# Renaming of semaphores and helpers, removal of unused tensors, and tighter sizing of the small statistics tiles in the two-layer GNN kernel

A Trainium2 kernel in raw Bass, reviewed for correctness before it was run.

## The reference

~~~python
import numpy as np
import jax
import jax.numpy as jnp
def _softmax(x, axis=-1):
    return jax.nn.softmax(x, axis=axis)
def _gelu(x):
    return jax.nn.gelu(x, approximate=True)
def _silu(x):
    return jax.nn.silu(x)
def _sigmoid(x):
    return jax.nn.sigmoid(x)
def _layernorm(x, axis=-1, eps=1e-05):
    m = jnp.mean(x, axis=axis, keepdims=True)
    v = jnp.var(x, axis=axis, keepdims=True)
    return (x - m) / jnp.sqrt(v + eps)
def _scatter_add(tgt, idx, src, axis=0):
    return tgt.at[idx].add(src)
def _segment_sum(src, seg, n):
    return jax.ops.segment_sum(src, seg, n)
kernel_name = 'mk_gnn_preln_d2_gnn_r8_71c7cb'
def setup_inputs(seed: int=0):
    np.random.seed(seed)
    _w = jnp.asarray
    def _rec_inputs():
        import jax
        import jax.numpy as jnp
        _gk = jax.random.key(seed)
        x = -0.0002928 + 1 * jax.random.normal(jax.random.fold_in(_gk, 1), (1024, 512), jnp.float32)
        src = jax.random.randint(jax.random.fold_in(_gk, 2), (16384,), 0, 1024, jnp.int32)
        dst = jnp.minimum((1024 * jax.random.uniform(jax.random.fold_in(_gk, 3), (16384,)) ** 2.0).astype(jnp.int32), 8191)
        _o = jnp.argsort(dst, stable=True)
        src = src[_o]
        dst = dst[_o]
        return (x, src, dst)
    x, src, dst = _rec_inputs()
    def _L0_gnn_setup():
        import jax, jax.numpy as jnp
        import numpy as np
        NEG = -1000000.0
        key = jax.random.key(seed)
        ks = jax.random.split(key, 8)
        N, D_IN, D_Q, D_K, E = (1024, 512, 512, 512, 32768)
        s = 1.0 / np.sqrt(D_IN)
        return {'x': jax.random.normal(ks[0], (N, D_IN), dtype=jnp.float32), 'edge_index': jax.random.randint(ks[1], (2, E), 0, N, dtype=jnp.int64), 'Wq': jax.random.normal(ks[2], (D_IN, D_Q), dtype=jnp.float32) * s, 'bq': jax.random.normal(ks[3], (D_Q,), dtype=jnp.float32) * 0.01, 'Wk': jax.random.normal(ks[4], (D_IN, D_K), dtype=jnp.float32) * s, 'bk': jax.random.normal(ks[5], (D_K,), dtype=jnp.float32) * 0.01, 'Wv': jax.random.normal(ks[6], (D_IN, D_K), dtype=jnp.float32) * s, 'bv': jax.random.normal(ks[7], (D_K,), dtype=jnp.float32) * 0.01}
    _L0_gnn_all = _L0_gnn_setup()
    _L0_gnn_in = {k: v for k, v in _L0_gnn_all.items() if k in ('Wq', 'bq', 'Wk', 'bk', 'Wv', 'bv')}
    del _L0_gnn_all
    def _L1_gnn_setup():
        import jax, jax.numpy as jnp
        import numpy as np
        N = 1250
        E = 20000
        IN_C = 512
        HID = 512
        OUT_C = 512
        BN_EPS = 1e-05
        key = jax.random.key(seed)
        ks = jax.random.split(key, 8)
        x = jax.random.normal(ks[0], (N, IN_C), dtype=jnp.float32)
        src = jax.random.randint(ks[1], (E,), 0, N)
        off = jax.random.randint(ks[2], (E,), 1, N)
        dst = (src + off) % N
        edge_index = jnp.stack([src, dst]).astype(jnp.int64)
        W1 = jax.random.normal(ks[3], (IN_C, HID), dtype=jnp.float32) * (1.0 / np.sqrt(IN_C))
        b1 = jnp.zeros((HID,), dtype=jnp.float32)
        gamma = jnp.ones((HID,), dtype=jnp.float32)
        beta = jnp.zeros((HID,), dtype=jnp.float32)
        W2 = jax.random.normal(ks[4], (HID, OUT_C), dtype=jnp.float32) * (1.0 / np.sqrt(HID))
        b2 = jnp.zeros((OUT_C,), dtype=jnp.float32)
        return {'x': x, 'W1': W1, 'b1': b1, 'gamma': gamma, 'beta': beta, 'W2': W2, 'b2': b2, 'edge_index': edge_index}
    _L1_gnn_all = _L1_gnn_setup()
    _L1_gnn_in = {k: v for k, v in _L1_gnn_all.items() if k in ('W1', 'b1', 'gamma', 'beta', 'W2', 'b2')}
    del _L1_gnn_all
    return {'x': x, 'src': src, 'dst': dst, 'L0_gnn_Wq': _L0_gnn_in['Wq'], 'L0_gnn_bq': _L0_gnn_in['bq'], 'L0_gnn_Wk': _L0_gnn_in['Wk'], 'L0_gnn_bk': _L0_gnn_in['bk'], 'L0_gnn_Wv': _L0_gnn_in['Wv'], 'L0_gnn_bv': _L0_gnn_in['bv'], 'L1_gnn_W1': _L1_gnn_in['W1'], 'L1_gnn_b1': _L1_gnn_in['b1'], 'L1_gnn_gamma': _L1_gnn_in['gamma'], 'L1_gnn_beta': _L1_gnn_in['beta'], 'L1_gnn_W2': _L1_gnn_in['W2'], 'L1_gnn_b2': _L1_gnn_in['b2']}
def reference(x, src, dst, L0_gnn_Wq, L0_gnn_bq, L0_gnn_Wk, L0_gnn_bk, L0_gnn_Wv, L0_gnn_bv, L1_gnn_W1, L1_gnn_b1, L1_gnn_gamma, L1_gnn_beta, L1_gnn_W2, L1_gnn_b2):
    import jax
    import jax.numpy as jnp
    def _L0_gnn_ref(x, edge_index, Wq, bq, Wk, bk, Wv, bv):
        import jax, jax.numpy as jnp
        import numpy as np
        NEG = -1000000.0
        q = x @ Wq + bq
        k = x @ Wk + bk
        v = x @ Wv + bv
        N = x.shape[0]
        adj = jnp.zeros((N, N), dtype=x.dtype).at[edge_index[0], edge_index[1]].set(1.0)
        a = q @ k.T / jnp.sqrt(jnp.asarray(q.shape[-1], dtype=x.dtype))
        a = a * adj + (1.0 - adj) * NEG
        attn = jax.nn.softmax(a, axis=-1)
        return attn @ v
    def _L1_gnn_ref(x, W1, b1, gamma, beta, W2, b2, edge_index):
        import jax, jax.numpy as jnp
        import numpy as np
        N = 1250
        E = 20000
        IN_C = 512
        HID = 512
        OUT_C = 512
        BN_EPS = 1e-05
        n = x.shape[0]
        loops = jnp.arange(n, dtype=edge_index.dtype)
        src = jnp.concatenate([edge_index[0], loops])
        dst = jnp.concatenate([edge_index[1], loops])
        deg = jax.ops.segment_sum(jnp.ones_like(dst, dtype=x.dtype), dst, num_segments=n)
        dinv = jnp.where(deg > 0, deg ** (-0.5), 0.0)
        w = dinv[src] * dinv[dst]
        def agg(h):
            return jax.ops.segment_sum(w[:, None] * h[dst], src, num_segments=n)
        h = x @ W1 + b1
        h = agg(h)
        mu = jnp.mean(h, axis=0)
        var = jnp.var(h, axis=0)
        h = gamma * (h - mu) * jax.lax.rsqrt(var + BN_EPS) + beta
        h = jax.nn.relu(h)
        h = h @ W2 + b2
        h = agg(h)
        return h
    edge_index = jnp.stack([src, dst])
    h = jnp.maximum(_layernorm(x, axis=-1), 0.0)
    x = x + _L0_gnn_ref(h, edge_index, L0_gnn_Wq, L0_gnn_bq, L0_gnn_Wk, L0_gnn_bk, L0_gnn_Wv, L0_gnn_bv)
    h = jnp.maximum(_layernorm(x, axis=-1), 0.0)
    x = x + _L1_gnn_ref(h, L1_gnn_W1, L1_gnn_b1, L1_gnn_gamma, L1_gnn_beta, L1_gnn_W2, L1_gnn_b2, edge_index)
    return x
_drawn_inputs = setup_inputs
def setup_inputs(seed=0):
    import zlib
    import numpy as np
    out = dict(_drawn_inputs(seed))
    spreads = {'L1_gnn_b1': (0.0, 0.1),
     'L1_gnn_gamma': (1.0, 0.2),
     'L1_gnn_beta': (0.0, 0.1),
     'L1_gnn_b2': (0.0, 0.1)}
    factors = {'L0_gnn_bq': 64.0, 'L0_gnn_bk': 64.0, 'L0_gnn_bv': 6.618}
    for name, (base, spread) in spreads.items():
        noise = np.random.default_rng([zlib.crc32(name.encode()), seed]).standard_normal(out[name].shape)
        drawn = base * np.exp(spread * noise) if base else spread * noise
        out[name] = jnp.asarray(drawn.astype(out[name].dtype))
    for name, factor in factors.items():
        out[name] = (out[name] * factor).astype(out[name].dtype)
    return out
~~~

## The kernel before

This version passed the check below.

Parts that the change does not touch are left out, as marked.

~~~python
from contextlib import ExitStack
import concourse.bass as bass
from concourse import mybir
P = 128
N = 1024
D = 512
E = 16384
NT = N // P
KC = D // P
NCH = E // P
HALF = 512
UNROLL = 4
RING = 4
BLOCKS = (7, 0, 1, 2, 3, 4, 5, 6)
QUOTAS = (3, 2, 2, 2, 2, 2, 2, 1)
TURNS = ((0, 1, 2, 3), (4, 5), (6, 7))
KV_BANKS = 3
LOADS = 2
XT = 4
EXACT = 4096.0
SCALE = float(D) ** -0.5
NEG = -1.0e6
EPS = 1e-5
ALU = mybir.AluOpType
ACT = mybir.ActivationFunctionType
AX = mybir.AxisListType
# ... lines 27 to 33 left out
def gnn_kernel(nc, x, src, dst, Wq, bq, Wk, bk, Wv, bv, W1, b1, gamma, beta, W2, b2, out):
    ctx = ExitStack()
    def sb(name, shape, dt, where=ctx):
        return where.enter_context(nc.sbuf_tensor(name, shape, dt))
    def shared(*groups):
        made = []
        for g in groups:
            s = ExitStack()
            made += [sb(name, shape, dt, s) for name, shape, dt in g]
            s.close()
        return made
    def hold(name, kib):
        sb(name, [P, 256 * kib], F32)
    hT, pT, w2, pT_, w2_raw, g32 = shared(
        [("hT", [P, 2, KC, N], F32R)],
        [("pT", [P, 2, 2, NT, P], F32R), ("w2", [P, 2, KC, D], F32R)],
        [("pT_", [P, 2, 2, NT, P], F32R), ("w2_raw", [P, 2, KC, D], F32)],
        [("g32", [P, KC, N], F32)])
    hold("region_hT", 32)
    wA, wA_raw, x1 = shared([("wA", [P, 2, KC, D], F32R)],
                            [("wA_raw", [P, 2, KC, D], F32)],
                            [("x1", [P, NT, D], F32)])
    hold("region_wA", 16)
    wB, wB_raw = shared([("wB", [P, 2, KC, D], F32R)], [("wB_raw", [P, 2, KC, D], F32)])
    hold("region_wB", 16)
    qh, src_oh, edge_i, edge_f = shared(
        [("qh", [P, NT, 2, KC * P], F32R)],
        [("src_oh", [P, RING, UNROLL, N], BF16)],
        [("edge_i", [P, 2, P], I32), ("edge_f", [P, 2, P], F32)])
    hold("region_qh", 32)
    kT, cnt = shared([("kT", [P, 2, KC, N], F32R)], [("cnt", [P, NT, N], F32R)])
    hold("region_kT", 32)
    v, zT = shared([("v", [P, NT, 2, D], F32R)], [("zT", [P, 2, KC, N], F32R)])
    hold("region_v", 32)
    T = sb("T", [P, 2, N], F32)
    cnt16 = sb("cnt16", [P, NT, N], I16)
    adj = sb("adj", [P, NT, N], U8)
    xt = sb("xt", [P, XT, D], F32)
    ht, iota = shared([("ht", [P, D], F32)], [("iota", [P, N], F16)])
    hold("region_ht", 2)
    dst_oh = sb("dst_oh", [P, RING, UNROLL, P], BF16)
    ecol = sb("ecol", [P, 2, NCH + UNROLL], F32)
    hnT, res, res_h, adjT = shared([("hnT", [P, 2, KC * P], F32R)],
                             [("res", [P, HALF], F32R), ("res_h", [P, 2, P], F32R)],
                             [("adjT", [P, 2, N], BF16)])
    hold("region_hnT", 4)
    vb = sb("vb", [P, 2, D], F32)
    bias_row = sb("bias_row", [P, 2, D], F32)
    ident = sb("ident", [P, P], F32)
    identb = sb("identb", [P, P], BF16)
    zerob = sb("zerob", [P, P], BF16)
    ones = sb("ones", [P, P], F32)
    half_pow = sb("half_pow", [P, NT], F32)
    bcol = sb("bcol", [P, 4, KC], F32)
    lohi = sb("lohi", [1, 2 * NT], I32)
    blk0 = sb("blk0", [P, NT], F32)
    chunk1 = sb("chunk1", [P, 2], F32)
    ext = sb("ext", [P, 2], F32)
    hit = sb("hit", [P, 3, NT], F32)
    span = sb("span", [P, 2, NT], F32)
    spanr = sb("spanr", [P, 2, NT], F32)
    lim = sb("lim", [P, 2, NT], F32)
    lsum = sb("lsum", [P, 4, NT], F32)
    lnc = sb("lnc", [P, 6, NT], F32)
    deg = sb("deg", [P, NT], F32)
    dinv = sb("dinv", [P, NT], F32)
    degm = sb("degm", [P, 4], F32)
    flag = sb("flag", [1, 1], I32)
    smx = sb("smx", [P, 4, NT], F32)
    bnst = sb("bnst", [P, 2, 6], F32)
    bnag = sb("bnag", [P, NT, 2], F32)
    bnc = sb("bnc", [P, 4, KC], F32)
    lnb = sb("lnb", [P, 4, NT], F32)
    ps = ctx.enter_context(nc.psum_tensor("ps", [P, 8, HALF], F32))
    bank = lambda b: ps[:, b, :]
    sem_names = """ident_ready iota_ready zeros_ready pad_ready consts item_raw item_biased item_hi item_lo cnt_act cnt_dve edges_in x_in0 x_in1 x_in2 x_in3 wA_in0 wA_in1 wB_in0 wB_in1 w2_in0 w2_in1 w_hi wk_lo w_lo hT_half_used bcol_in bias_in b1_in
    edge_f_ready ecol_ps ecol_ready span_ready span_max bounds_ready onehots onehots_used c_done c16
    adjT_ready adj_ps adj_evac  dinv_ready ln_sum ln_mean ln_sq ln_coef h_ready hT_ps hT_hi hT_lo
    kv_ps q_ps q_hi q_lo s_ps mask_set masked top_ready exp_done rinv_ready pT_ps p_hi p_lo
    pv_ps x1_ready bn_ready ln2_coef h2_ready h2T_ps h2T_hi h2T_lo w1_ps h1_tmp h1_hi h1_lo
    bc_ps bc_ready cnt_ready agg1_ps g_ready gstat z_coef z_ready z_hi z_lo w2_ps h2b_tmp h2b_hi h2b_lo
    agg2_ps out_ready out_done0 out_done1 out_done2 out_done3 small pool_small flag_max flag_ready res_ready res_used vb_small""".split()
    S = {n: ctx.enter_context(nc.semaphore(n)) for n in sem_names}
    kv = [("k", n, c) if what == "k" else ("v", KC * n + c, 0) for n in range(2) for what in "kv" for c in range(KC)]
    behind = [kv[sum(QUOTAS[:i]):sum(QUOTAS[:i + 1])] for i in range(NT)]
    kv_bank = lambda item: 5 + kv.index(item) % KV_BANKS
    EARLY = len(TURNS[0])
    items = []
    for i in range(NT):
        items += [("h", t, 0) for t in (TURNS[i] if 0 < i < len(TURNS) else ())] + behind[i]
    nth = lambda item: items.index(item) + 1
    turn_bank = lambda t: (2, 3, 5, 6)[t] if t < EARLY else 2 + t % 2
    q_bank = lambda g: (2, 6, 7, 5, 4, 7, 6, 7)[g]
    adj_bank = lambda i: 4 - i % 2
# ... lines 128 to 139 left out
    ACT_COUNTS, DVE_COUNTS = (0, 1, 2, 3), (4, 5, 6, 7)
    SPLIT_Q = next(i for i in range(NT) if kv[-KC - 1] in behind[i])
    block = ctx.enter_context(nc.Block())
    @block.sync
    def _(sp):
        sp.dma_start(edge_i[:, 0, :], dst.rearrange("(c j) -> c j", j=P)).then_inc(S["edges_in"], 16)
        sp.dma_start(edge_i[:, 1, :], src.rearrange("(c j) -> c j", j=P)).then_inc(S["edges_in"], 16)
        def load_x(n):
            if XT <= n < NT + XT:
                sp.wait_ge(S["h_ready"], n - XT + 1)
            if n >= NT + XT:
                sp.wait_ge(S["x1_ready"], n - NT - XT + 1)
            sp.dma_start(xt[:, n % XT, :], x[(n % NT) * P:(n % NT + 1) * P, :]).then_inc(S[f"x_in{n % XT}"], 16)
        def load_w(i):
# ... lines 154 to 160 left out
        for i, b in enumerate((bq, bk, gamma, beta)):
            sp.dma_start(bcol[:, i, :], b.rearrange("(c p) -> p c", p=P),
                         allow_slow_non_contiguous=True).then_inc(S["bcol_in"], 16)
        load_w(1)
        sp.dma_start(bias_row[:, 0, :], bv.rearrange("(o n) -> o n", o=1).to_broadcast([P, D])).then_inc(S["bias_in"], 16)
        sp.dma_start(bias_row[:, 1, :], b1.rearrange("(o n) -> o n", o=1).to_broadcast([P, D])).then_inc(S["b1_in"], 16)
        for t in range(XT, NT):
            load_x(t)
        for t in range(XT):
            load_x(NT + t)
        sp.wait_ge(S["kv_ps"], kv.index(("k", 1, KC - 1)) + 1)
        load_w(2)
        sp.wait_ge(S["kv_ps"], len(kv))
        load_w(3)
        sp.wait_ge(S["item_biased"], NT)
        sp.dma_start(bias_row[:, 0, :], b2.rearrange("(o n) -> o n", o=1).to_broadcast([P, D])).then_inc(S["bias_in"], 16)
        sp.wait_ge(S["q_ps"], 2 * KC)
        load_w(4)
        for t in range(XT, NT):
            load_x(NT + t)
        for t in range(NT):
            sp.wait_ge(S["out_ready"], t + 1)
            sp.dma_start(out[t * P:(t + 1) * P, :], xt[:, t % XT, :]).then_inc(S[f"out_done{t % XT}"], 16)
        for u in range(XT):
            sp.wait_ge(S[f"out_done{u}"], 16 * NT // XT)
    @block.gpsimd
    def _(pool):
        def pw(out_, in_, w):
            return pool.tensor_tensor(out_, in_, half_pow[:, 0:w], ALU.pow)
        pool.memset(ident[:, :], 0.0).then_inc(S["small"], 1)
        pool.iota(blk0[:, :], pattern=[[P, NT]], base=0, channel_multiplier=0,
                  allow_small_or_imprecise_dtypes=True)
        pool.iota(chunk1[:, 0:1], pattern=[[0, 1]], base=1, channel_multiplier=1,
                  allow_small_or_imprecise_dtypes=True)
        pool.iota(chunk1[:, 1:2], pattern=[[0, 1]], base=NCH, channel_multiplier=-1,
                  allow_small_or_imprecise_dtypes=True).then_inc(S["iota_ready"], 1)
        pool.memset(zerob[:, :], 0.0).then_inc(S["zeros_ready"], 1)
        pool.wait_ge(S["small"], 1)
        pool.affine_select(out=ident[:, :], in_=ident[:, :], compare_op=ALU.not_equal, fill=1.0, base=0,
                           pattern=[[-1, P]], channel_multiplier=1).then_inc(S["ident_ready"], 1)
        pool.iota(iota[:, :], pattern=[[1, N]], base=0, channel_multiplier=0,
                  allow_small_or_imprecise_dtypes=True).then_inc(S["iota_ready"], 1)
        pool.memset(half_pow[:, :], -0.5)
        pool.memset(ones[:, :], 1.0)
        pool.wait_ge(S["ident_ready"], 1)
        pool.tensor_copy(identb[:, :], ident[:, :]).then_inc(S["consts"], 1)
        pool.wait_ge(S["span_ready"], 1)
        pool.partition_all_reduce(spanr[:, :, :].rearrange("p a b -> p (a b)"),
                                  span[:, :, :].rearrange("p a b -> p (a b)"), P,
                                  bass.bass_isa.ReduceOp.max).then_inc(S["span_max"], 1)
        n_small = [0]
        def step(ins):
            n_small[0] += 1
            ins.then_inc(S["pool_small"], 1)
            pool.wait_ge(S["pool_small"], n_small[0])
        def ln1_mean(t):
            pool.wait_ge(S["ln_sum"], t + 1)
            pool.tensor_scalar(lnc[:, 0, t:t + 1], lsum[:, 0, t:t + 1], -1.0 / D, 0.0, ALU.mult,
                               ALU.add).then_inc(S["ln_mean"], 1)
        def ln1_coef(t):
            pool.wait_ge(S["ln_sq"], t + 1)
            step(pool.tensor_scalar(lnc[:, 1, t:t + 1], lsum[:, 1, t:t + 1], 1.0 / D, EPS, ALU.mult, ALU.add))
            step(pw(lnc[:, 2, t:t + 1], lnc[:, 1, t:t + 1], 1))
            pool.tensor_tensor(lnc[:, 3, t:t + 1], lnc[:, 0, t:t + 1], lnc[:, 2, t:t + 1],
                               ALU.mult).then_inc(S["ln_coef"], 1)
        def ln1(pair):
            for t in pair:
# ... lines 228 to 230 left out
        def split_w(i, loads=range(LOADS)):
            for j in loads:
                pool.wait_ge(S["w_hi"], i * LOADS + j + 1)
                pool.tensor_tensor(weight_load(i, j, "lo"), weight_load(i, j, "raw"), weight_load(i, j, "hi").bitcast(F32),
                                   ALU.subtract).then_inc(S["w_lo"], 1)
        def split_item(item):
            i = nth(item)
            buf = vb[:, i % 2, :]
            if item[0] == "v":
                pool.wait_ge(S["item_raw"], i)
                pool.tensor_tensor(buf, buf, bias_row[:, 0, :], ALU.add).then_inc(S["item_biased"], 1)
            pool.wait_ge(S["item_hi"], i)
            if item[0] == "h":
                buf = buf.rearrange("p (k n) -> p k n", k=KC)
            pool.tensor_tensor(item_dest(item, 1), buf, item_dest(item, 0).bitcast(F32),
                               ALU.subtract).then_inc(S["item_lo"], 1)
        ln1((0, 1))
        ln1((2, 3))
        split_w(0, (1,))
        split_w(1)
        pool.wait_ge(S["bias_in"], 16)
        for i in range(NT):
            if 0 < i < len(TURNS):
                for t in TURNS[i]:
                    split_item(("h", t, 0))
            if i + 1 < len(TURNS):
                ln1(TURNS[i + 1])
            for item in behind[i]:
                split_item(item)
            if i == SPLIT_Q:
                split_w(2)
        pool.wait_ge(S["flag_max"], 1)
        pw(dinv[:, :], deg[:, :], NT).then_inc(S["dinv_ready"], 1)
        pool.partition_all_reduce(degm[:, 2:3], degm[:, 1:2], P,
                                  bass.bass_isa.ReduceOp.max).then_inc(S["flag_max"], 1)
        def mask_fill(t):
            if t >= 2:
                pool.wait_ge(S["pT_ps"], t - 1)
            pool.memset(T[:, t % 2, :], NEG / SCALE).then_inc(S["mask_set"], 1)
        def ln2_coef(t):
            pool.wait_ge(S["bn_ready"], t + 1)
            step(pool.tensor_scalar(lnb[:, 0, t:t + 1], bnag[:, t, 1:2], 1.0, EPS, ALU.mult, ALU.add))
            step(pw(lnb[:, 1, t:t + 1], lnb[:, 0, t:t + 1], 1))
            pool.tensor_scalar(lnb[:, 3, t:t + 1], bnag[:, t, 0:1], lnb[:, 1, t:t + 1], -1.0, ALU.mult,
                               ALU.mult).then_inc(S["ln2_coef"], 1)
        mask_fill(0)
        mask_fill(1)
        split_w(3)
        for t in range(NT):
            ln2_coef(t)
            if t + 2 < NT:
                mask_fill(t + 2)
            if 0 <= t - 1 < LOADS:
                split_w(4, (t - 1,))
        for c in range(KC):
            pool.wait_ge(S["gstat"], c + 1)
            step(pool.tensor_scalar(bnc[:, 0, c:c + 1], bnag[:, c, 1:2], 1.0, EPS, ALU.mult, ALU.add))
            step(pw(bnc[:, 1, c:c + 1], bnc[:, 0, c:c + 1], 1))
            if c == 0:
                pool.wait_ge(S["bcol_in"], 64)
            step(pool.tensor_tensor(bnc[:, 2, c:c + 1], bnc[:, 1, c:c + 1], bcol[:, 2, c:c + 1], ALU.mult))
            step(pool.tensor_tensor(bnc[:, 0, c:c + 1], bnag[:, c, 0:1], bnc[:, 2, c:c + 1], ALU.mult))
            pool.tensor_tensor(bnc[:, 3, c:c + 1], bcol[:, 3, c:c + 1], bnc[:, 0, c:c + 1],
                               ALU.subtract).then_inc(S["z_coef"], 1)
    @block.scalar
    def _(act):
        def split_w(i, loads=range(LOADS)):
            for j in loads:
                act.wait_ge(S[f"{weights[i][3]}{j}"], weights[i][4])
                act.activation(weight_load(i, j, "hi"), weight_load(i, j, "raw"),
                               ACT.Copy).then_inc(S["w_hi"], 1)
        def hT_hi(t):
            act.wait_ge(S["hT_ps"], t + 1)
            act.activation(hT[:, 0, :, t * P:(t + 1) * P], bank(turn_bank(t)).rearrange("p (k n) -> p k n", k=KC),
                           ACT.Copy).then_inc(S["hT_hi"], 1)
        def adj_out(i):
            act.wait_ge(S["adj_ps"], i + 1)
            act.activation(adj[:, :, BLOCKS[i] * P:(BLOCKS[i] + 1) * P],
                           bank(adj_bank(i)).bitcast(BF16).rearrange("p (s n) -> p s n", s=NT),
                           ACT.Copy).then_inc(S["adj_evac"], 1)
        def layer_norms(pair):
            h = lambda t: T[:, (t % KC) // 2, (t % 2) * D:(t % 2 + 1) * D]
            for t in pair:
                act.wait_ge(S[f"x_in{t % XT}"], 16 * (t // XT + 1))
                if t >= KC:
                    act.wait_ge(S["hT_ps"], t - KC + 1)
                act.activation(h(t), xt[:, t % XT, :], ACT.Copy, accum_out=lsum[:, 0, t:t + 1]).then_inc(S["ln_sum"], 1)
            for t in pair:
                act.wait_ge(S["ln_mean"], t + 1)
                act.activation(h(t), xt[:, t % XT, :], ACT.Square, bias=lnc[:, 0, t:t + 1],
                               accum_out=lsum[:, 1, t:t + 1]).then_inc(S["ln_sq"], 1)
            for t in pair:
                act.wait_ge(S["ln_coef"], t + 1)
                act.activation(h(t), xt[:, t % XT, :], ACT.Relu, bias=lnc[:, 3, t:t + 1],
                               scale=lnc[:, 2, t:t + 1]).then_inc(S["h_ready"], 1)
        def counts(i):
            b = BLOCKS[i]
            act.wait_ge(S["c_done"], i + 1)
            act.activation(cnt16[:, b, :], ps[:, 0:2, :].rearrange("p a n -> p (a n)"), ACT.Copy,
                           accum_out=deg[:, b:b + 1]).then_inc(S["c16"], 1)
# ... lines 331 to 357 left out
        layer_norms((2, 3))
        act.wait_ge(S["bcol_in"], 64)
        for i in range(NT):
            if i < len(TURNS):
# ... lines 362 to 377 left out
        adj_out(NT - 1)
        def q_hi(g):
            n, c = divmod(g, KC)
            act.wait_ge(S["q_ps"], g + 1)
            act.activation(qh[:, 4 * n:4 * n + 4, 0, c * P:(c + 1) * P], bank(q_bank(g)), ACT.Identity,
                           bias=bcol[:, 0, c:c + 1]).then_inc(S["q_hi"], 1)
        for g in range(KC + 1):
            q_hi(g)
        def softmax_exp(t):
            act.wait_ge(S["top_ready"], t + 1)
            act.activation(T[:, t % 2, :], T[:, t % 2, :], ACT.Exp, bias=smx[:, 1, t:t + 1], scale=SCALE,
                           accum_out=smx[:, 2, t:t + 1]).then_inc(S["exp_done"], 1)
        def p_hi(t):
            act.wait_ge(S["pT_ps"], t + 1)
            if t >= 2:
                act.wait_ge(S["pv_ps"], t - 1)
            act.activation(pT[:, t % 2, 0, :, :], ps[:, 4:6, :].rearrange("p a (k n) -> p (a k) n", n=P),
                           ACT.Copy).then_inc(S["p_hi"], 1)
        def h2_relu(t):
            act.wait_ge(S["ln2_coef"], t + 1)
            if t >= 1:
                act.wait_ge(S["h2T_ps"], t)
            act.activation(ht[:, :], x1[:, t, :], ACT.Relu, bias=lnb[:, 3, t:t + 1],
                           scale=lnb[:, 1, t:t + 1]).then_inc(S["h2_ready"], 1)
        def h2T_hi(t):
            act.wait_ge(S["h2T_ps"], t + 1)
            if t >= 1:
                act.wait_ge(S["w1_ps"], t)
            act.activation(hnT[:, 0, :], bank(7), ACT.Copy).then_inc(S["h2T_hi"], 1)
        def h1_hi(t):
            act.wait_ge(S["h1_tmp"], t + 1)
            act.activation(qh[:, t, 0, :], vb[:, t % 2, :], ACT.Copy, scale=dinv[:, t:t + 1]).then_inc(S["h1_hi"], 1)
        def count_parts(blocks):
            for b in blocks:
                act.activation(cnt[:, b, :], cnt16[:, b, :], ACT.Copy).then_inc(S["cnt_act"], 1)
        act.wait_ge(S["dinv_ready"], 1)
        for i in range(NT + 2):
            if i >= 2:
                h2_relu(i - 2)
                h2T_hi(i - 2)
            if i == 1:
                q_hi(KC + 2)
                act.wait_ge(S["hT_half_used"], 1)
            if 1 <= i <= NT:
                p_hi(i - 1)
# ... lines 423 to 430 left out
            if i == NT + 1:
                act.wait_ge(S["bc_ps"], 1)
                act.activation(T[:, 1, :], ps[:, 4:6, :].rearrange("p a n -> p (a n)"),
                               ACT.Copy).then_inc(S["bc_ready"], 1)
            if i >= 2:
                h1_hi(i - 2)
            if 0 <= i - 3 < LOADS:
                split_w(4, (i - 3,))
            if i == NT - 1:
                act.wait_ge(S["s_ps"], NT)
                count_parts(ACT_COUNTS)
        for c in range(KC):
            act.wait_ge(S["z_coef"], c + 1)
            act.activation(g32[:, c, :], g32[:, c, :], ACT.Relu, bias=bnc[:, 3, c:c + 1],
                           scale=bnc[:, 2, c:c + 1]).then_inc(S["z_ready"], 1)
            act.wait_ge(S["z_ready"], c + 1)
            act.activation(zT[:, 0, c, :], g32[:, c, :], ACT.Copy).then_inc(S["z_hi"], 1)
        for t in range(NT):
            act.wait_ge(S["h2b_tmp"], t + 1)
            act.activation(qh[:, t, 0, :], vb[:, t % 2, :], ACT.Copy, scale=dinv[:, t:t + 1]).then_inc(S["h2b_hi"], 1)
    @block.vector
    def _(dve):
        n_small = [0]
        def step(ins):
            n_small[0] += 1
            ins.then_inc(S["vb_small"], 1)
            dve.wait_ge(S["vb_small"], n_small[0])
        dve.memset(ecol[:, :, NCH:], -1.0).then_inc(S["pad_ready"], 1)
        dve.wait_ge(S["edges_in"], 32)
        dve.tensor_copy(edge_f[:, :, :], edge_i[:, :, :]).then_inc(S["edge_f_ready"], 1)
        dve.wait_ge(S["edge_f_ready"], 1)
        dve.tensor_reduce(ext[:, 0:1], edge_f[:, 0, :], AX.X, ALU.min)
        step(dve.tensor_reduce(ext[:, 1:2], edge_f[:, 0, :], AX.X, ALU.max))
        dve.wait_ge(S["iota_ready"], 1)
        dve.tensor_scalar(hit[:, 0, :], blk0[:, :], ext[:, 1:2], None, ALU.is_le)
        step(dve.tensor_scalar(hit[:, 1, :], blk0[:, :], float(P - 1), ext[:, 0:1], ALU.add, ALU.is_ge))
        step(dve.tensor_tensor(hit[:, 2, :], hit[:, 0, :], hit[:, 1, :], ALU.mult))
        dve.tensor_scalar(span[:, 0, :], hit[:, 2, :], chunk1[:, 0:1], None, ALU.mult)
        dve.tensor_scalar(span[:, 1, :], hit[:, 2, :], chunk1[:, 1:2], None, ALU.mult).then_inc(S["span_ready"], 1)
        dve.wait_ge(S["ecol_ps"], 1)
        dve.tensor_copy(ecol[:, :, 0:NCH], bank(6)[:, 0:2 * P].rearrange("p (a n) -> p a n", a=2)).then_inc(S["ecol_ready"], 1)
        dve.wait_ge(S["span_max"], 1)
        step(dve.tensor_scalar(lim[0:1, 0, :], spanr[0:1, 1, :], -1.0, float(NCH), ALU.mult, ALU.add))
        step(dve.tensor_scalar(lim[0:1, 0, :], lim[0:1, 0, :], float(NCH - 1), None, ALU.min))
        step(dve.scalar_tensor_tensor(out=lim[0:1, 1, :], in0=lim[0:1, 0, :], scalar=1.0, in1=spanr[0:1, 0, :],
                                      op0=ALU.add, op1=ALU.max))
        dve.tensor_copy(lohi[0:1, :], lim[0:1, :, :].rearrange("p a b -> p (a b)")).then_inc(S["bounds_ready"], 1)
        dve.wait_ge(S["bounds_ready"], 1)
        dve.wait_ge(S["ecol_ready"], 1)
        def adj_cols(i):
            b = BLOCKS[i]
            dve.wait_ge(S["c16"], i + 1)
            if i >= 2:
                dve.wait_ge(S["adj_ps"], i - 1)
            dve.tensor_scalar(adjT[:, i % 2, :], cnt16[:, b, :], 1.0, None, ALU.min).then_inc(S["adjT_ready"], 1)
            dve.wait_ge(S["adjT_ready"], i + 1)
            dve.tensor_tensor(cnt16[:, b, b * P:(b + 1) * P], cnt16[:, b, b * P:(b + 1) * P], identb[:, :], ALU.add)
        def hT_lo(t):
            dve.wait_ge(S["hT_hi"], t + 1)
            dve.tensor_tensor(hT[:, 1, :, t * P:(t + 1) * P],
                              bank(turn_bank(t)).rearrange("p (k n) -> p k n", k=KC),
                              hT[:, 0, :, t * P:(t + 1) * P].bitcast(F32), ALU.subtract).then_inc(S["hT_lo"], 1)
        made = dve.alloc_register("made")
        dve.reg_mov(made, 0)
        dve.wait_ge(S["pad_ready"], 1)
        dve.wait_ge(S["iota_ready"], 2)
        dve.wait_ge(S["consts"], 1)
        for i, b in enumerate(BLOCKS):
            if i >= 2:
# ... lines 500 to 502 left out
            with dve.Fori(first, end, UNROLL) as c:
                k = dve.snap(made, min_val=0, max_val=NT * NCH // UNROLL)
                slot = k & (RING - 1)
                dve.wait_ge(S["onehots_used"], k + 1)
                for j in range(UNROLL):
                    dve.tensor_scalar(src_oh[:, bass.ds(slot, 1), j, :].rearrange("p a n -> p (a n)"), iota[:, :],
                                      ecol[:, 1, bass.ds(c + j, 1)], None, ALU.is_equal)
                last = dve.tensor_tensor(
                    dst_oh[:, bass.ds(slot, 1), :, :].rearrange("p a j n -> p (a j) n"),
                    iota[:, b * P:(b + 1) * P].rearrange("p (o n) -> p o n", o=1).to_broadcast([P, UNROLL, P]),
                    ecol[:, 0, bass.ds(c, UNROLL)].rearrange("p (n o) -> p n o", o=1).to_broadcast(
                        [P, UNROLL, P]), ALU.is_equal)
                last.then_inc(S["onehots"], 1)
                dve.reg_add(made, made, 1)
            if i == 0:
                dve.wait_ge(S["w_hi"], 1)
                dve.tensor_tensor(weight_load(0, 0, "lo"), weight_load(0, 0, "raw"),
                                  weight_load(0, 0, "hi").bitcast(F32), ALU.subtract).then_inc(S["wk_lo"], 1)
                for t in TURNS[0]:
                    hT_lo(t)
        adj_cols(NT - 2)
        adj_cols(NT - 1)
        step(dve.tensor_scalar(deg[:, :], deg[:, :], 1.0, None, ALU.add))
        dve.tensor_reduce(degm[:, 1:2], deg[:, :], AX.X, ALU.max).then_inc(S["flag_max"], 1)
        dve.wait_ge(S["flag_max"], 1)
        dve.wait_ge(S["flag_max"], 2)
        step(dve.tensor_scalar(degm[0:1, 3:4], degm[0:1, 2:3], EXACT, None, ALU.is_gt))
        dve.tensor_copy(flag[0:1, 0:1], degm[0:1, 3:4]).then_inc(S["flag_ready"], 1)
        def q_lo(g):
            n, c = divmod(g, KC)
            at = lambda part: qh[:, 4 * n:4 * n + 4, part, c * P:(c + 1) * P]
            dve.wait_ge(S["q_hi"], g + 1)
            dve.scalar_tensor_tensor(out=at(1), in0=bank(q_bank(g)).rearrange("p (t n) -> p t n", t=4),
                                     scalar=bcol[:, 0, c:c + 1], in1=at(0).bitcast(F32), op0=ALU.add,
                                     op1=ALU.subtract).then_inc(S["q_lo"], 1)
        dve.wait_ge(S["bcol_in"], 64)
        for g in range(KC + 1):
            q_lo(g)
        def mask_and_max(t):
            dve.wait_ge(S["mask_set"], t + 1)
            dve.wait_ge(S["s_ps"], t + 1)
            dve.copy_predicated(T[:, t % 2, :], adj[:, t, :],
                                ps[:, 2 * (t % 2):2 * (t % 2) + 2, :].rearrange("p a n -> p (a n)")
                                ).then_inc(S["masked"], 1)
            dve.wait_ge(S["masked"], t + 1)
            step(dve.tensor_reduce(smx[:, 0, t:t + 1], T[:, t % 2, :], AX.X, ALU.max))
            dve.tensor_scalar(smx[:, 1, t:t + 1], smx[:, 0, t:t + 1], -SCALE, None, ALU.mult).then_inc(S["top_ready"], 1)
        def p_lo(t):
            dve.wait_ge(S["p_hi"], t + 1)
            dve.tensor_tensor(pT[:, t % 2, 1, :, :], ps[:, 4:6, :].rearrange("p a (k n) -> p (a k) n", n=P),
                              pT[:, t % 2, 0, :, :].bitcast(F32), ALU.subtract).then_inc(S["p_lo"], 1)
            dve.wait_ge(S["exp_done"], t + 1)
            dve.reciprocal(smx[:, 3, t:t + 1], smx[:, 2, t:t + 1]).then_inc(S["rinv_ready"], 1)
        def residual(t):
            n = NT + t
            dve.wait_ge(S[f"x_in{n % XT}"], 16 * (n // XT + 1))
            dve.wait_ge(S["rinv_ready"], t + 1)
            dve.wait_ge(S["pv_ps"], t + 1)
            dve.scalar_tensor_tensor(out=x1[:, t, :], in0=bank(6), scalar=smx[:, 3, t:t + 1], in1=xt[:, n % XT, :],
                                     op0=ALU.mult, op1=ALU.add).then_inc(S["x1_ready"], 1)
            dve.wait_ge(S["x1_ready"], t + 1)
            step(dve.bn_stats(bnst[:, 0, :], x1[:, t, :]))
            dve.bn_aggr(bnag[:, t, :], bnst[:, 0:1, :]).then_inc(S["bn_ready"], 1)
            dve.wait_ge(S["bn_ready"], t + 1)
        def h2T_lo(t):
            dve.wait_ge(S["h2T_hi"], t + 1)
            dve.tensor_tensor(hnT[:, 1, :], bank(7), hnT[:, 0, :].bitcast(F32), ALU.subtract).then_inc(S["h2T_lo"], 1)
        def h1_out(t):
            dve.wait_ge(S["w1_ps"], t + 1)
            dve.tensor_tensor(vb[:, t % 2, :], bank(7), bias_row[:, 1, :], ALU.add).then_inc(S["h1_tmp"], 1)
            dve.wait_ge(S["h1_hi"], t + 1)
            dve.scalar_tensor_tensor(out=qh[:, t, 1, :], in0=vb[:, t % 2, :], scalar=dinv[:, t:t + 1],
                                     in1=qh[:, t, 0, :].bitcast(F32), op0=ALU.mult,
                                     op1=ALU.subtract).then_inc(S["h1_lo"], 1)
        dve.wait_ge(S["b1_in"], 16)
        for i in range(NT + 2):
# ... lines 579 to 592 left out
            if i == NT - 1:
                for b in DVE_COUNTS:
                    dve.tensor_copy(cnt[:, b, :], cnt16[:, b, :]).then_inc(S["cnt_dve"], 1)
            if 1 <= i <= NT:
                residual(i - 1)
        def z_lo(c):
            dve.wait_ge(S["z_hi"], c + 1)
            dve.tensor_tensor(zT[:, 1, c, :], g32[:, c, :], zT[:, 0, c, :].bitcast(F32),
                              ALU.subtract).then_inc(S["z_lo"], 1)
        dve.wait_ge(S["flag_ready"], 1)
        large = dve.value_load(flag[0:1, 0:1], min_val=0, max_val=1)
        def rest_of_counts(g, cols, h_cols=None):
            with dve.If(large > 0):
                with dve.Fori(0, NT) as d:
                    dve.wait_ge(S["res_used"], d + g * NT + 1)
                    w = cols.stop - cols.start
                    if h_cols:
                        dve.tensor_copy(res_h[:, :, :], qh[:, bass.ds(d, 1), :, h_cols].rearrange(
                            "p t a n -> p (t a) n").bitcast(F32))
                    dve.tensor_tensor(res[:, 0:w], cnt16[:, bass.ds(d, 1), cols].rearrange("p t n -> p (t n)"),
                                      cnt[:, bass.ds(d, 1), cols].rearrange("p t n -> p (t n)").bitcast(F32),
                                      ALU.subtract).then_inc(S["res_ready"], 1)
        dve.wait_ge(S["cnt_act"], len(ACT_COUNTS))
        dve.wait_ge(S["bc_ready"], 1)
        for c in range(KC):
            for n in range(2):
                g = 2 * c + n
                rest_of_counts(g, slice(n * HALF, (n + 1) * HALF), slice(c * P, (c + 1) * P))
                dve.wait_ge(S["agg1_ps"], g + 1)
                dve.tensor_tensor(g32[:, c, n * HALF:(n + 1) * HALF], bank(g),
                                  T[:, 1, n * HALF:(n + 1) * HALF], ALU.mult).then_inc(S["g_ready"], 1)
                dve.wait_ge(S["g_ready"], g + 1)
                step(dve.bn_stats(bnst[:, n, :], g32[:, c, n * HALF:(n + 1) * HALF]))
            dve.bn_aggr(bnag[:, c, :], bnst[:, :, :]).then_inc(S["gstat"], 1)
            dve.wait_ge(S["gstat"], c + 1)
            if c >= 1:
                z_lo(c - 1)
        z_lo(KC - 1)
        dve.wait_ge(S["bias_in"], 32)
        for t in range(NT + 1):
            if t < NT:
                dve.wait_ge(S["w2_ps"], t + 1)
                if t >= 2:
                    dve.wait_ge(S["h2b_lo"], t - 1)
                dve.tensor_tensor(vb[:, t % 2, :], bank(t), bias_row[:, 0, :], ALU.add).then_inc(S["h2b_tmp"], 1)
            if t >= 1:
                u = t - 1
                dve.wait_ge(S["h2b_hi"], u + 1)
                dve.scalar_tensor_tensor(out=qh[:, u, 1, :], in0=vb[:, u % 2, :], scalar=dinv[:, u:u + 1],
                                         in1=qh[:, u, 0, :].bitcast(F32), op0=ALU.mult,
                                         op1=ALU.subtract).then_inc(S["h2b_lo"], 1)
        for t in range(NT):
            rest_of_counts(2 * KC + t, slice(t * P, (t + 1) * P))
            dve.wait_ge(S["agg2_ps"], t + 1)
            if t >= XT:
                dve.wait_ge(S[f"out_done{t % XT}"], 16 * (t // XT))
            dve.scalar_tensor_tensor(out=xt[:, t % XT, :], in0=bank(t), scalar=dinv[:, t:t + 1],
                                     in1=x1[:, t, :], op0=ALU.mult, op1=ALU.add).then_inc(S["out_ready"], 1)
    @block.tensor
    def _(pe):
        def three(out_, stat, mov, first, last):
            pe.matmul(out_, stat(1), mov(0), start=first, stop=False)
            pe.matmul(out_, stat(0), mov(1), start=False, stop=False)
            return pe.matmul(out_, stat(0), mov(0), start=False, stop=last)
        pe.wait_ge(S["ident_ready"], 1)
        pe.wait_ge(S["edge_f_ready"], 1)
        for i in range(2):
            m = pe.transpose(bank(6)[:, i * P:(i + 1) * P], edge_f[:, i, :], ident[:, :])
        m.then_inc(S["ecol_ps"], 1)
        def hT_turn(t):
            pe.wait_ge(S["h_ready"], t + 1)
            if t == EARLY:
                pe.wait_ge(S["hT_lo"], EARLY)
            if t >= EARLY + 2:
                pe.wait_ge(S["item_raw"], nth(("h", t - 2, 0)))
            for k in range(KC):
                m = pe.transpose(bank(turn_bank(t))[:, k * P:(k + 1) * P],
# ... lines 670 to 916 left out
_INS = ["x", "src", "dst", "L0_gnn_Wq", "L0_gnn_bq", "L0_gnn_Wk", "L0_gnn_bk", "L0_gnn_Wv", "L0_gnn_bv",
        "L1_gnn_W1", "L1_gnn_b1", "L1_gnn_gamma", "L1_gnn_beta", "L1_gnn_W2", "L1_gnn_b2"]
def kernel(**inputs):
# ... lines 920 to 924 left out
    for name in _INS:
        a = np.ascontiguousarray(inputs[name])
        arrays[name + "_in"] = a
        args.append(nc.dram_tensor(name + "_in", a.shape, mybir.dt.from_np(a.dtype), kind="ExternalInput").ap())
    args.append(nc.dram_tensor("out_0", (N, D), F32, kind="ExternalOutput").ap())
# ... lines 930 to 933 left out
~~~

## The change

The change tidies the kernel without altering its computation. It drops the `ones` tile and the `cnt_ready` semaphore, shrinks `lsum`, `lnc`, `degm` and `lnb` to the slots in use, and renumbers the slots that move. Semaphores get clearer names and are grouped by phase, and the tensor that only holds space below `w2_raw` is named as a placeholder. The instruction order of every engine stays the same, apart from one Pool memset that goes away.

~~~diff
--- before.py
+++ after.py
@@ -43,12 +43,12 @@
             s.close()
         return made
     def hold(name, kib):
         sb(name, [P, 256 * kib], F32)
-    hT, pT, w2, pT_, w2_raw, g32 = shared(
+    hT, pT, w2, _, w2_raw, g32 = shared(
         [("hT", [P, 2, KC, N], F32R)],
         [("pT", [P, 2, 2, NT, P], F32R), ("w2", [P, 2, KC, D], F32R)],
-        [("pT_", [P, 2, 2, NT, P], F32R), ("w2_raw", [P, 2, KC, D], F32)],
+        [("pT_place", [P, 2, 2, NT, P], F32R), ("w2_raw", [P, 2, KC, D], F32)],
         [("g32", [P, KC, N], F32)])
     hold("region_hT", 32)
     wA, wA_raw, x1 = shared([("wA", [P, 2, KC, D], F32R)],
                             [("wA_raw", [P, 2, KC, D], F32)],
@@ -72,48 +72,56 @@
     ht, iota = shared([("ht", [P, D], F32)], [("iota", [P, N], F16)])
     hold("region_ht", 2)
     dst_oh = sb("dst_oh", [P, RING, UNROLL, P], BF16)
     ecol = sb("ecol", [P, 2, NCH + UNROLL], F32)
-    hnT, res, res_h, adjT = shared([("hnT", [P, 2, KC * P], F32R)],
-                             [("res", [P, HALF], F32R), ("res_h", [P, 2, P], F32R)],
-                             [("adjT", [P, 2, N], BF16)])
+    hnT, res, res_h, adjT = shared(
+        [("hnT", [P, 2, KC * P], F32R)],
+        [("res", [P, HALF], F32R), ("res_h", [P, 2, P], F32R)],
+        [("adjT", [P, 2, N], BF16)])
     hold("region_hnT", 4)
     vb = sb("vb", [P, 2, D], F32)
     bias_row = sb("bias_row", [P, 2, D], F32)
     ident = sb("ident", [P, P], F32)
     identb = sb("identb", [P, P], BF16)
     zerob = sb("zerob", [P, P], BF16)
-    ones = sb("ones", [P, P], F32)
     half_pow = sb("half_pow", [P, NT], F32)
     bcol = sb("bcol", [P, 4, KC], F32)
-    lohi = sb("lohi", [1, 2 * NT], I32)
     blk0 = sb("blk0", [P, NT], F32)
     chunk1 = sb("chunk1", [P, 2], F32)
     ext = sb("ext", [P, 2], F32)
     hit = sb("hit", [P, 3, NT], F32)
     span = sb("span", [P, 2, NT], F32)
     spanr = sb("spanr", [P, 2, NT], F32)
     lim = sb("lim", [P, 2, NT], F32)
-    lsum = sb("lsum", [P, 4, NT], F32)
-    lnc = sb("lnc", [P, 6, NT], F32)
+    lohi = sb("lohi", [1, 2 * NT], I32)
+    lsum = sb("lsum", [P, 2, NT], F32)
+    lnc = sb("lnc", [P, 4, NT], F32)
     deg = sb("deg", [P, NT], F32)
     dinv = sb("dinv", [P, NT], F32)
-    degm = sb("degm", [P, 4], F32)
+    degm = sb("degm", [P, 3], F32)
     flag = sb("flag", [1, 1], I32)
     smx = sb("smx", [P, 4, NT], F32)
     bnst = sb("bnst", [P, 2, 6], F32)
     bnag = sb("bnag", [P, NT, 2], F32)
+    lnb = sb("lnb", [P, 3, NT], F32)
     bnc = sb("bnc", [P, 4, KC], F32)
-    lnb = sb("lnb", [P, 4, NT], F32)
     ps = ctx.enter_context(nc.psum_tensor("ps", [P, 8, HALF], F32))
     bank = lambda b: ps[:, b, :]
-    sem_names = """ident_ready iota_ready zeros_ready pad_ready consts item_raw item_biased item_hi item_lo cnt_act cnt_dve edges_in x_in0 x_in1 x_in2 x_in3 wA_in0 wA_in1 wB_in0 wB_in1 w2_in0 w2_in1 w_hi wk_lo w_lo hT_half_used bcol_in bias_in b1_in
-    edge_f_ready ecol_ps ecol_ready span_ready span_max bounds_ready onehots onehots_used c_done c16
-    adjT_ready adj_ps adj_evac  dinv_ready ln_sum ln_mean ln_sq ln_coef h_ready hT_ps hT_hi hT_lo
-    kv_ps q_ps q_hi q_lo s_ps mask_set masked top_ready exp_done rinv_ready pT_ps p_hi p_lo
-    pv_ps x1_ready bn_ready ln2_coef h2_ready h2T_ps h2T_hi h2T_lo w1_ps h1_tmp h1_hi h1_lo
-    bc_ps bc_ready cnt_ready agg1_ps g_ready gstat z_coef z_ready z_hi z_lo w2_ps h2b_tmp h2b_hi h2b_lo
-    agg2_ps out_ready out_done0 out_done1 out_done2 out_done3 small pool_small flag_max flag_ready res_ready res_used vb_small""".split()
+    sem_names = """
+    ident_zeroed ident_ready zeros_ready pad_ready iota_ready consts
+    edges_in edge_f_ready ecol_ps ecol_ready span_ready span_max bounds_ready
+    x_in0 x_in1 x_in2 x_in3 bcol_in bias_in b1_in
+    wA_in0 wA_in1 wB_in0 wB_in1 w2_in0 w2_in1 w_hi wk_lo w_lo
+    ln_sum ln_mean ln_sq ln_coef h_ready hT_ps hT_hi hT_lo hT_half_used
+    onehots onehots_used c_done c16 adjT_ready adj_ps adj_evac
+    kv_ps item_raw item_biased item_hi item_lo
+    flag_max flag_ready dinv_ready q_ps q_hi q_lo
+    s_ps mask_set masked top_ready exp_done rinv_ready pT_ps p_hi p_lo pv_ps x1_ready
+    bn_ready ln2_coef h2_ready h2T_ps h2T_hi h2T_lo w1_ps h1_tmp h1_hi h1_lo
+    cnt_act cnt_dve bc_ps bc_ready agg1_ps g_ready g_stats z_coef z_ready z_hi z_lo
+    w2_ps h2b_tmp h2b_hi h2b_lo agg2_ps out_ready out_done0 out_done1 out_done2 out_done3
+    res_ready res_used pool_step dve_step
+    """.split()
     S = {n: ctx.enter_context(nc.semaphore(n)) for n in sem_names}
     kv = [("k", n, c) if what == "k" else ("v", KC * n + c, 0) for n in range(2) for what in "kv" for c in range(KC)]
     behind = [kv[sum(QUOTAS[:i]):sum(QUOTAS[:i + 1])] for i in range(NT)]
     kv_bank = lambda item: 5 + kv.index(item) % KV_BANKS
@@ -186,34 +194,33 @@
     @block.gpsimd
     def _(pool):
         def pw(out_, in_, w):
             return pool.tensor_tensor(out_, in_, half_pow[:, 0:w], ALU.pow)
-        pool.memset(ident[:, :], 0.0).then_inc(S["small"], 1)
+        pool.memset(ident[:, :], 0.0).then_inc(S["ident_zeroed"], 1)
         pool.iota(blk0[:, :], pattern=[[P, NT]], base=0, channel_multiplier=0,
                   allow_small_or_imprecise_dtypes=True)
         pool.iota(chunk1[:, 0:1], pattern=[[0, 1]], base=1, channel_multiplier=1,
                   allow_small_or_imprecise_dtypes=True)
         pool.iota(chunk1[:, 1:2], pattern=[[0, 1]], base=NCH, channel_multiplier=-1,
                   allow_small_or_imprecise_dtypes=True).then_inc(S["iota_ready"], 1)
         pool.memset(zerob[:, :], 0.0).then_inc(S["zeros_ready"], 1)
-        pool.wait_ge(S["small"], 1)
+        pool.wait_ge(S["ident_zeroed"], 1)
         pool.affine_select(out=ident[:, :], in_=ident[:, :], compare_op=ALU.not_equal, fill=1.0, base=0,
                            pattern=[[-1, P]], channel_multiplier=1).then_inc(S["ident_ready"], 1)
         pool.iota(iota[:, :], pattern=[[1, N]], base=0, channel_multiplier=0,
                   allow_small_or_imprecise_dtypes=True).then_inc(S["iota_ready"], 1)
         pool.memset(half_pow[:, :], -0.5)
-        pool.memset(ones[:, :], 1.0)
         pool.wait_ge(S["ident_ready"], 1)
         pool.tensor_copy(identb[:, :], ident[:, :]).then_inc(S["consts"], 1)
         pool.wait_ge(S["span_ready"], 1)
         pool.partition_all_reduce(spanr[:, :, :].rearrange("p a b -> p (a b)"),
                                   span[:, :, :].rearrange("p a b -> p (a b)"), P,
                                   bass.bass_isa.ReduceOp.max).then_inc(S["span_max"], 1)
-        n_small = [0]
+        n_steps = [0]
         def step(ins):
-            n_small[0] += 1
-            ins.then_inc(S["pool_small"], 1)
-            pool.wait_ge(S["pool_small"], n_small[0])
+            n_steps[0] += 1
+            ins.then_inc(S["pool_step"], 1)
+            pool.wait_ge(S["pool_step"], n_steps[0])
         def ln1_mean(t):
             pool.wait_ge(S["ln_sum"], t + 1)
             pool.tensor_scalar(lnc[:, 0, t:t + 1], lsum[:, 0, t:t + 1], -1.0 / D, 0.0, ALU.mult,
                                ALU.add).then_inc(S["ln_mean"], 1)
@@ -260,9 +267,9 @@
             if i == SPLIT_Q:
                 split_w(2)
         pool.wait_ge(S["flag_max"], 1)
         pw(dinv[:, :], deg[:, :], NT).then_inc(S["dinv_ready"], 1)
-        pool.partition_all_reduce(degm[:, 2:3], degm[:, 1:2], P,
+        pool.partition_all_reduce(degm[:, 1:2], degm[:, 0:1], P,
                                   bass.bass_isa.ReduceOp.max).then_inc(S["flag_max"], 1)
         def mask_fill(t):
             if t >= 2:
                 pool.wait_ge(S["pT_ps"], t - 1)
@@ -270,9 +277,9 @@
         def ln2_coef(t):
             pool.wait_ge(S["bn_ready"], t + 1)
             step(pool.tensor_scalar(lnb[:, 0, t:t + 1], bnag[:, t, 1:2], 1.0, EPS, ALU.mult, ALU.add))
             step(pw(lnb[:, 1, t:t + 1], lnb[:, 0, t:t + 1], 1))
-            pool.tensor_scalar(lnb[:, 3, t:t + 1], bnag[:, t, 0:1], lnb[:, 1, t:t + 1], -1.0, ALU.mult,
+            pool.tensor_scalar(lnb[:, 2, t:t + 1], bnag[:, t, 0:1], lnb[:, 1, t:t + 1], -1.0, ALU.mult,
                                ALU.mult).then_inc(S["ln2_coef"], 1)
         mask_fill(0)
         mask_fill(1)
         split_w(3)
@@ -282,9 +289,9 @@
                 mask_fill(t + 2)
             if 0 <= t - 1 < LOADS:
                 split_w(4, (t - 1,))
         for c in range(KC):
-            pool.wait_ge(S["gstat"], c + 1)
+            pool.wait_ge(S["g_stats"], c + 1)
             step(pool.tensor_scalar(bnc[:, 0, c:c + 1], bnag[:, c, 1:2], 1.0, EPS, ALU.mult, ALU.add))
             step(pw(bnc[:, 1, c:c + 1], bnc[:, 0, c:c + 1], 1))
             if c == 0:
                 pool.wait_ge(S["bcol_in"], 64)
@@ -396,9 +403,9 @@
         def h2_relu(t):
             act.wait_ge(S["ln2_coef"], t + 1)
             if t >= 1:
                 act.wait_ge(S["h2T_ps"], t)
-            act.activation(ht[:, :], x1[:, t, :], ACT.Relu, bias=lnb[:, 3, t:t + 1],
+            act.activation(ht[:, :], x1[:, t, :], ACT.Relu, bias=lnb[:, 2, t:t + 1],
                            scale=lnb[:, 1, t:t + 1]).then_inc(S["h2_ready"], 1)
         def h2T_hi(t):
             act.wait_ge(S["h2T_ps"], t + 1)
             if t >= 1:
@@ -449,13 +456,13 @@
             act.wait_ge(S["h2b_tmp"], t + 1)
             act.activation(qh[:, t, 0, :], vb[:, t % 2, :], ACT.Copy, scale=dinv[:, t:t + 1]).then_inc(S["h2b_hi"], 1)
     @block.vector
     def _(dve):
-        n_small = [0]
+        n_steps = [0]
         def step(ins):
-            n_small[0] += 1
-            ins.then_inc(S["vb_small"], 1)
-            dve.wait_ge(S["vb_small"], n_small[0])
+            n_steps[0] += 1
+            ins.then_inc(S["dve_step"], 1)
+            dve.wait_ge(S["dve_step"], n_steps[0])
         dve.memset(ecol[:, :, NCH:], -1.0).then_inc(S["pad_ready"], 1)
         dve.wait_ge(S["edges_in"], 32)
         dve.tensor_copy(edge_f[:, :, :], edge_i[:, :, :]).then_inc(S["edge_f_ready"], 1)
         dve.wait_ge(S["edge_f_ready"], 1)
@@ -522,13 +529,13 @@
                     hT_lo(t)
         adj_cols(NT - 2)
         adj_cols(NT - 1)
         step(dve.tensor_scalar(deg[:, :], deg[:, :], 1.0, None, ALU.add))
-        dve.tensor_reduce(degm[:, 1:2], deg[:, :], AX.X, ALU.max).then_inc(S["flag_max"], 1)
+        dve.tensor_reduce(degm[:, 0:1], deg[:, :], AX.X, ALU.max).then_inc(S["flag_max"], 1)
         dve.wait_ge(S["flag_max"], 1)
         dve.wait_ge(S["flag_max"], 2)
-        step(dve.tensor_scalar(degm[0:1, 3:4], degm[0:1, 2:3], EXACT, None, ALU.is_gt))
-        dve.tensor_copy(flag[0:1, 0:1], degm[0:1, 3:4]).then_inc(S["flag_ready"], 1)
+        step(dve.tensor_scalar(degm[0:1, 2:3], degm[0:1, 1:2], EXACT, None, ALU.is_gt))
+        dve.tensor_copy(flag[0:1, 0:1], degm[0:1, 2:3]).then_inc(S["flag_ready"], 1)
         def q_lo(g):
             n, c = divmod(g, KC)
             at = lambda part: qh[:, 4 * n:4 * n + 4, part, c * P:(c + 1) * P]
             dve.wait_ge(S["q_hi"], g + 1)
@@ -622,10 +629,10 @@
                 dve.tensor_tensor(g32[:, c, n * HALF:(n + 1) * HALF], bank(g),
                                   T[:, 1, n * HALF:(n + 1) * HALF], ALU.mult).then_inc(S["g_ready"], 1)
                 dve.wait_ge(S["g_ready"], g + 1)
                 step(dve.bn_stats(bnst[:, n, :], g32[:, c, n * HALF:(n + 1) * HALF]))
-            dve.bn_aggr(bnag[:, c, :], bnst[:, :, :]).then_inc(S["gstat"], 1)
-            dve.wait_ge(S["gstat"], c + 1)
+            dve.bn_aggr(bnag[:, c, :], bnst[:, :, :]).then_inc(S["g_stats"], 1)
+            dve.wait_ge(S["g_stats"], c + 1)
             if c >= 1:
                 z_lo(c - 1)
         z_lo(KC - 1)
         dve.wait_ge(S["bias_in"], 32)
~~~

## The check

The check is the build for the chip, then a run in the instruction-level simulator with its race detector on. The run must end, and the outputs must be finite and agree with the reference within bounds. The ways it can end:

A. it passes
B. a data race: two accesses to the same memory (SBUF, PSUM or DRAM) that nothing orders, a PSUM bank conflict among them
C. a semaphore race: a wait that different increments can meet, or an increment or clear that is not ordered with a wait and can change what the wait sees
D. deadlock or hang: instructions wait on each other for ever, whether the build finds the cycle, the simulator stops, or the run times out
E. NaN or inf turns up in an output or on the way
F. wrong values: finite, but they differ from the reference by more than the check allows
G. a read of memory that was never written or still holds another tile's data, or an access out of bounds
H. the build refuses the kernel: no space, an operand or instruction that the hardware rules do not allow, or a check of the builder such as low-precision accumulation
I. the chip stops the program with an error

## The review, before the run

The change has no new data path. The risks are a missed rename, a slot outside a shrunken tile, a removed producer that still had a reader, and a shift of addresses.

**Overlaid regions.** `hT, pT, w2, _, w2_raw, g32 = shared(...)` unpacks six names from groups of 1, 2, 2 and 1 tensors. `pT_place` keeps the shape of `pT_`, which is 2·2·8·128·4 = 16 KiB per partition. `w2_raw` therefore still lies exactly over `w2`, and `region_hT` still holds 32 KiB. The later `def _(sp)` rebinds `_`, but nothing reads the placeholder. The `hnT` group is only re-wrapped.

**degm, 4 to 3 columns.**
- DVE reduces into `degm[:, 0:1]` and increments `flag_max`.
- Pool waits for 1, reads column 0, writes column 1 and increments again.
- DVE waits for 2, reads `degm[0:1, 1:2]`, writes `degm[0:1, 2:3]` under `step`, and copies that column to `flag`.

All three columns are written before they are read. The old 1/2/3 mapping became 0/1/2 at every use.

**lnb, 4 to 3 rows.** Pool writes rows 0, 1 and now 2. The ACT Relu reads `bias=lnb[:, 2, t:t + 1]` and `scale=lnb[:, 1, t:t + 1]` after `ln2_coef >= t + 1`. Writer and reader moved together.

**lsum and lnc.** ACT accumulates into `lsum` rows 0 and 1. Pool writes `lnc` rows 0 to 3, and ACT reads rows 0, 2 and 3. The new sizes of 2 and 4 rows cover this. The three hidden lines in `ln1` have room only for the calls to `ln1_mean` and `ln1_coef`.

**Semaphores.** Comparing the two lists name by name gives four renames and one removal.
- `small` becomes `ident_zeroed`, `pool_small` becomes `pool_step`, `vb_small` becomes `dve_step`, and `gstat` becomes `g_stats`.
- `ident_zeroed` gets one increment and one Pool wait for 1.
- `g_stats` gets four increments, and both Pool and DVE wait for `c + 1`.
- Both `step` helpers still count from a private list, with one increment per wait.
- `cnt_ready` is dropped. The conversions to `cnt` signal `cnt_act` and `cnt_dve`, four each, so it has no visible producer.
- Every other old name is still listed, and none appears twice.

**Removed memset of `ones`.** `consts` is incremented by the later copy to `identb`, so its count and meaning stay the same. `half_pow` is still ordered before its first use in `pw`: the preceding `step` waits for a later Pool instruction to complete.

The remaining question is whether the hidden PE code reads `ones`. The degree maximum uses `partition_all_reduce`. The `bc_ps` broadcast can be made from `dinv` and `ident` alone. A ones matmul would instead need a scaled diagonal, and no semaphore exists that would hand one to PE. A leftover use would raise a name error during the build.

**Addresses and space.** Usage falls by 512 bytes for `ones`, 64 each for `lsum` and `lnc`, 32 for `lnb` and 4 for `degm`, before any padding. All tensors after `zerob` are 4-byte types, and every removed size is a multiple of four. The Trainium skill's SBUF page asks only that an operand start at a multiple of its element size, so the 12-byte `degm` cannot misalign `flag` or `smx`. Moving `lohi` changes only its address.

**Other areas.** PSUM banks, accumulation flags, loop trip counts, DMA shapes and ring depths are untouched. No arithmetic changed, so the numerics are those of the passing version. No tile loses a write that a visible reader needs.

The place deserving the least trust is the removal of `ones`, because lines 670 to 916 are not shown. The evidence still favours it being dead.

Chances: A 94%, B 1%, C 0.5%, D 0.5%, E 0.5%, F 0.5%, G 0.5%, H 2%, I 0.5%.

Forecast: A.

## The result

The version passed the check.

## Why

The version is a rename and resize. It passes because every slot that moved has its writer and all its shown readers moved together, and no wait lost its producer.

**`degm`, from four columns to three.** DVE writes the local maximum with `dve.tensor_reduce(degm[:, 0:1], ...)` and increments `flag_max`. Pool waits for 1, then runs `pool.partition_all_reduce(degm[:, 1:2], degm[:, 0:1], P, ...)`, which makes `flag_max` 2. DVE waits for 2, writes `degm[0:1, 2:3]` from `degm[0:1, 1:2]`, and copies column 2 into `flag`. Had the compare kept its old input `degm[0:1, 2:3]`, it would have read a column nothing had written. That index is still inside the smaller tile, so no bounds check would catch it (not run).

For this place the pass is weaker evidence than the lines. The inputs give `dst` 0 when u < 1/32, so its expected count is 16384/32 = 512, and that is the most frequent value. The degree stays far below `EXACT = 4096.0`, and the right flag is 0. A wrong column holding any finite value up to 4096 would also have given 0.

**`lnb`, from four rows to three.** Pool writes row 2 with `pool.tensor_scalar(lnb[:, 2, t:t + 1], ...)` and increments `ln2_coef`. ACT waits for `t + 1` and reads `bias=lnb[:, 2, t:t + 1]`. If only one side had moved, the other would index row 3 of a three-row tile (not run).

**`lsum` and `lnc`.** Shown code uses `lsum` rows 0 and 1 and `lnc` rows 0 to 3, which fill the new sizes of 2 and 4 exactly. One row fewer in either would have cut off a used row.

**The overlay.** `pT` takes 2·2·8·128·4 bytes, which is 16 KiB, and `pT_place` keeps that shape. `w2_raw` therefore still starts 16 KiB into the region, over `w2`. Dropping the tensor because its name is unused would have moved `w2_raw` to the start of the region, onto `pT` (not run).

**Semaphores.** Four names changed and each use changed with its list entry: `ident_zeroed`, `pool_step`, `dve_step`, `g_stats`. `g_stats` gets one increment in each of the four trips over `c`, against waits for `c + 1` on Pool and DVE. Both `step` helpers still pair one increment with one wait. A missed rename would be a failed lookup in `S` while the program is built.

**Removed names.** The pass settles what the shown lines could not: no code traced at build reads `ones`, `pT_` or `S["cnt_ready"]`, since each would stop the Python. The memset of `ones` carried no increment, so `consts` and `ident_ready` keep their counts.

**Addresses.** Every tile shown allocated after `zerob` is a 4-byte type and each size removed is a multiple of four, so the shifted tiles stay aligned.

The evidence does not show the arm under `dve.If(large > 0)` being executed. The expected degrees say it was skipped.

## On a chip

Nothing shown is a run on a chip. By the code, the change removes no wait and only takes one unsignalled memset out of the Pool stream, so it adds no new dependence on ordering. The Trainium skill's GPSIMD page says consecutive Pool instructions do not order the eight cores against each other, but `half_pow` is filled and read partition by partition, so each core reads only what it wrote itself.

## The review in hindsight

The forecast was right. The deciding step was mechanical: the two semaphore lists were compared name by name, and for each shrunken tile the highest slot in use was set beside the new size, with the writer named and, for all but `lsum`, the reader on another engine. The `degm` chain was followed through Pool and back to DVE, which is where a stale index could have stayed inside the tile.

The review placed its least trust in the removal of `ones` and said that a leftover use "would raise a name error during the build". That is the correct way for it to fail, and the pass closes it.

One thing could have been added. The review showed by index that the flag is computed correctly, but did not note that the expected largest degree is about 512 against a threshold of 4096. The run therefore exercises only the zero value of the flag, and the reading of the indices carries that point alone.

## What to carry to other kernels

When slots of a tile are renumbered, list every writer and reader of each slot, and look hardest at old indices that remain inside the smaller tile, since a bounds check cannot see those. When a name that looks unused is cleaned up, ask whether its tensor holds an address for something else, as `pT_place` does below `w2_raw`. A leftover use of a deleted or renamed Python name fails while the program is built if that code is traced and nothing else binds the name, whereas a wrong slot that only feeds a rarely taken branch may not show in a passing run.
